# A change to a kernel

A Trainium2 kernel in raw Bass. Each change is traced through the code before it is run; then its result is given, and at the end why.

## The inputs

From the reference program:

~~~python
kernel_name = 'mk_cond_resid_d4_seqx_r4_c012d0'
~~~

The reference program's inputs, by name, type and shape:

~~~text
x: float32 [64, 64, 512]
itok_B_0_15: int32 [64]
itok_B_0_6: int32 [64]
itok_Bx257_0_4111: int32 [64, 257]
itok_B_37_3939: int32 [64]
itok_B_0_7: int32 [64]
fside_8xS_0: float32 [8, 64]
L0_cond_W: float32 [16, 512, 512]
L0_cond_b: float32 [16, 512]
L1_cond_W: float32 [512, 512]
L1_cond_A: float32 [8, 16, 512]
L1_cond_Bm: float32 [8, 512, 16]
L1_cond_scalings: float32 [8]
L2_cond_Wq: float32 [512, 512]
L2_cond_Wk: float32 [256, 512]
L2_cond_Wv: float32 [256, 512]
L2_cond_Wo: float32 [512, 512]
L2_cond_q_norm_scale: float32 [64]
L2_cond_k_norm_scale: float32 [64]
L2_cond_k_blocks: float32 [4112, 4, 16, 64]
L2_cond_v_blocks: float32 [4112, 4, 16, 64]
L3_cond_weights: float32 [8, 64, 64]
~~~

## The kernel

This version passes the check below. Parts that the changes do not touch are left out, as marked.

~~~python
import concourse.bass as bass
from concourse import mybir
from contextlib import ExitStack
F32 = mybir.dt.float32
F32R = mybir.dt.float32r
I32 = mybir.dt.int32
ALU = mybir.AluOpType
ACT = mybir.ActivationFunctionType
AX = mybir.AxisListType
NB, T, D = 64, 64, 512
P = 128
DC = D // P
NP = NB // 2
NE, NA, RANK, NS = 16, 8, 16, 8
H, G, HD = 8, 4, 64
GP = G // 2
# ... lines 17 to 19 left out
KVD = 2 * G * HD
# ... lines 21 to 42 left out
KV_EARLY = 4
PACE = 3
PV_INCS = 1
WARM, WARM_X, WARM_T, WARM_Q, WARM_KEYS = 9, 6, 6, 24, 26
OWN = P
BANK = 512
S0 = (0, 3 * BANK - NK, NK, 3 * BANK - 2 * NK)
PLACE = (0, 1, 3, 2)
XT0 = 4 * DC * D
ROT0 = XT0 + 2 * DC * P
TAB0 = ROT0 + 3 * 12 * HD
CS0 = TAB0 + 2 * 2 * 4 * 32
def build(nc, a):
    ctx = ExitStack()
    with ctx:
        def sb(name, shape, dt=F32, scope=ctx):
            return scope.enter_context(nc.sbuf_tensor(name, shape, dt))
        def sem(name):
            return ctx.enter_context(nc.semaphore(name))
# ... lines 62 to 68 stand in the diff
        ident = sb("ident", [P, P])
        iota = sb("iota", [P, WIN])
        gains = sb("gains", [P, 2, 4, 32])
        reals = sb("reals", [P, REALS])
        fcols, mrow, run_row, scaling = (reals[:, c0:c1] for c0, c1 in zip(REAL_COLS, REAL_COLS[1:]))
        gain_in = reals[:, REAL_COLS[4]:].rearrange("p (w d) -> p w d", w=2)
        numbers = sb("numbers", [P, 1 + NB], I32)
        own_len, kvl_row = numbers[:, 0:1], numbers[:, 1:]
        ids_sb = sb("ids_sb", [1, 4, NB], I32)
        neg_half = sb("neg_half", [P, 12])
        first_key = sb("first_key", [P, NB])
        odd_i = sb("odd_i", [P, NB], I32)
        odd = sb("odd", [P, NB])
        beyond = sb("beyond", [P, NB])
        idx = sb("idx", [P, NB, 4], I32)
        scol = sb("scol", [P, 24])
        icol = sb("icol", [P, 16], I32)
        win_i = sb("win_i", [P, 2, WSLOT], I32)
        win_f = sb("win_f", [P, 2, WSLOT])
# ... lines 88 to 104 left out
        ring = sb("ring", [P, KV_SLOTS * 3 * KVD])
# ... lines 106 to 111 left out
        x_in = sb("x_in", [P, 2, D])
        bias_in = sb("bias_in", [P, 2, D])
        xb = x_in
        x1 = sb("x1", [P, 2, D])
        x2 = sb("x2", [P, 2, D])
        sq = sb("sq", [P, 12, HD])
        ss = sb("ss", [P, 2, 12])
        rms = sb("rms", [P, 2, 12])
        q_rot = sb("q_rot", [P, 2, D])
        kv_out = sb("kv_out", [P, 2, KVD])
        q_t = sb("q_t", [P, 2, 2, DC, T])
        stage = sb("stage", [P, DC * (2 * D + KVD)])
        w1_stage = stage[:, 0:DC * D].rearrange("p (c n) -> p c n", c=DC)
        wqkv_stage = stage[:, DC * D:].rearrange("p (c n) -> p c n", c=DC)
        wo_stage = w1_stage
        tok_row = stage[:, 0:NRUN * BLK].rearrange("p (r o) -> p r o", o=BLK)
        with ExitStack() as first:
            w1_hi, w1_lo = (sb(n, [P, DC, D], F32R, first) for n in ("w1_hi", "w1_lo"))
            wqkv_hi, wqkv_lo = (sb(n, [P, DC, D + KVD], F32R, first) for n in ("wqkv_hi", "wqkv_lo"))
# ... lines 131 to 137 stand in the diff
            x1t_hi, x1t_lo, x2t_hi, x2t_lo = (sb(n, [P, DC, P], F32R, first) for n in ("x1t_hi", "x1t_lo", "x2t_hi", "x2t_lo"))
        q_in = sb("q_in", [P, 4, GP, P])
        wo_hi, wo_lo = (sb(n, [P, DC, D], F32R) for n in ("wo_hi", "wo_lo"))
        kt = sb("kt", [P, 2, GP, T + NK])
        big = sb("big", [P, 2 * 2 * G * NK])
        sm = big[:, 0:2 * G * NK].rearrange("p (s g n) -> p s g n", s=2, g=G)
        prob = big[:, 2 * G * NK:].rearrange("p (s n) -> p s n", s=2)
        mask = sb("mask", [P, 2, T + NK])
        neg_max = sb("neg_max", [P, 2, G])
        row_sum = sb("row_sum", [P, 2, G])
        recip = sb("recip", [P, 2, G])
        pt = sb("pt", [P, 2, 2, 2, P])
        pt2 = sb("pt2", [P, 2, P])
        ot_hi, ot_lo = (sb(n, [P, 2, DC, P], F32R) for n in ("ot_hi", "ot_lo"))
        x2_in, x3, x4 = x_in, bias_in, x1
        bd = sb("bd", [P, 2, P])
        sbias = sb("sbias", [P, 2, 1])
        banks = ctx.enter_context(nc.psum_tensor("banks", [P, 8 * BANK], F32))
        ps = [banks[:, BANK * i:BANK * (i + 1)] for i in range(8)]
        ps_l0, ps_t2, ps_t3, ps_t1, ps_q, ps_kv, ps_la, ps_l1 = ps
        ps_s = [banks[:, n:n + NK] for n in S0]
        ps_kt, ps_pt, ps_pt2, ps_x = ps[3], ps[4:6], ps[6][:, 0:GP * P], ps[7]
        ps_o = [ps[4 + p][:, 0:P] for p in range(GP)]
        o_view = banks[:, 4 * BANK:6 * BANK].rearrange("p (g n) -> p g n", g=GP)[:, :, 0:P].rearrange("p g (c t) -> p g c t", t=T)
# ... lines 162 to 169 left out
        rows_ready, idx_t, idx_ready = sem("rows_ready"), sem("idx_t"), sem("idx_ready")
        ld_in = [sem(f"ld_in{i}") for i in range(2)]
        ld_xt = [sem(f"ld_xt{i}") for i in range(2)]
        ld_w0 = [sem(f"ld_w0{i}") for i in range(4)]
        ld_first, ld_rope = sem("ld_first"), sem("ld_rope")
        l0_done, t1_done, la_done, h_done = sem("l0_done"), sem("t1_done"), sem("la_done"), sem("h_done")
        t2_done, qkv_done, t3_done = sem("t2_done"), sem("qkv_done"), sem("t3_done")
        x1_ready, x2_ready = sem("x1_ready"), sem("x2_ready")
        ld_pb = [sem(f"ld_pb{i}") for i in range(2)]
        pa_ready, pb_hi_ready, pb_ready, pb_set = sem("pa_ready"), sem("pb_hi_ready"), sem("pb_ready"), sem("pb_set")
        xa_hi_ready, xa_ready = sem("xa_hi_ready"), sem("xa_ready")
        ss_ready, ab_ready = sem("ss_ready"), sem("ab_ready")
        wo_hi_ready, wo_lo_ready, othi_ready = sem("wo_hi_ready"), sem("wo_lo_ready"), sem("othi_ready")
        w_hi_ready, w1_lo_ready, wqkv_lo_ready = sem("w_hi_ready"), sem("w1_lo_ready"), sem("wqkv_lo_ready")
        x1hi_ready, x1lo_ready, x2hi_ready, x2lo_ready = (sem(n) for n in ("x1hi_ready", "x1lo_ready", "x2hi_ready", "x2lo_ready"))
        x1t_ready, qt_ready, sqv_ready = sem("x1t_ready"), sem("qt_ready"), sem("sqv_ready")
        xb_ready, tab_ready, rms_a, rms_ready = sem("xb_ready"), sem("tab_ready"), sem("rms_a"), sem("rms_ready")
        rot_sum, rot_ready = sem("rot_sum"), sem("rot_ready")
        kv_done, sqk_ready, v_ready, k_last, q_last = (sem(n) for n in ("kv_done", "sqk_ready", "v_ready", "k_last", "q_last"))
# ... lines 189 to 195 stand in the diff
        s_shared, s_done, kt_done, pt_done, pv_done = sem("s_shared"), sem("s_done"), sem("kt_done"), sem("pt_done"), sem("pv_done")
        wo_done, l3_done = sem("wo_done"), sem("l3_done")
        ld_mask = sem("ld_mask")
        mask_ready, sm_ready, recip_ready = sem("mask_ready"), sem("sm_ready"), sem("recip_ready")
        pt0_ready, pt1_ready, pt2_ready, ot_ready = sem("pt0_ready"), sem("pt1_ready"), sem("pt2_ready"), sem("ot_ready")
        x3_ready, x4_ready = sem("x3_ready"), sem("x4_ready")
        e_ready, kt_ready, prob_ready = sem("e_ready"), sem("kt_ready"), sem("prob_ready")
        st_out = [sem(f"st_out{i}") for i in range(2)]
        SMALL_DMAS = 2
        IN_DMAS = 5
        TOK_PARTS = 4
        PAIR_DMAS = 5
        def loop(eng, step, slots, first, end, last):
            for n in range(first):
                step(n, n // slots, n % slots)
            with eng.Fori(first // slots, last // slots) as j:
                for s in range(slots):
                    step(j * slots + s, j, s)
            for n in range(last, end):
# ... lines 215 to 218 left out
        def on(n, lag, count):
            return not isinstance(n, int) or 0 <= n - lag < count
        def wait(eng, semaphore, value):
            if not isinstance(value, int) or value > 0:
                eng.wait_ge(semaphore, value)
# ... lines 224 to 230 left out
        def _(sp):
# ... lines 232 to 234 left out
            def load_in(k, j, s):
# ... lines 236 to 238 left out
                sp.dma_start(xt[:, s, :, :], a["xt"][bass.ds(k, 1)].rearrange("o p c t -> (o p) c t")).then_inc(ld_xt[s], 16)
                for h in range(2):
                    e = sp.value_load(ids_sb[0:1, 0, bass.ds(k * 2 + h, 1)], min_val=0, max_val=NE - 1)
                    sp.dma_start(w0[:, 2 * s + h, :], a["w0"][bass.ds(e, 1)].rearrange("o p n -> (o p) n")).then_inc(
                        ld_w0[2 * s + h], 16)
                    if h == 0:
                        sp.dma_start(x_in[:, s, :], a["x"][bass.ds(k, 1)].rearrange("o p d -> (o p) d")).then_inc(ld_in[s], 16)
                    sp.dma_start(bias_in[T * h:T * h + T, s, :], a["b0"][bass.ds(e, 1)].rearrange(
                        "o d -> (o d)").partition_broadcast(T)).then_inc(ld_in[s], 16)
                    p0 = sp.value_load(ids_sb[0:1, 2, bass.ds(k * 2 + h, 1)], min_val=0, max_val=NSLOT * BLK - T)
                    sp.dma_start(cs[T * h:T * h + T, s, :], a["rope"][bass.ds(p0, T), :]).then_inc(ld_in[s], 16)
            def load_first():
                half = DC * D // 2
                expert = []
                for h in range(2):
                    expert.append(sp.value_load(ids_sb[0:1, 0, h:h + 1], min_val=0, max_val=NE - 1))
                    sp.dma_start(w0[:, h, 0:half], a["w0"][bass.ds(expert[h], 1), :, 0:half].rearrange("o p n -> (o p) n")).then_inc(
                        ld_first, 16)
                for h in range(2):
                    sp.dma_start(w0[:, h, half:], a["w0"][bass.ds(expert[h], 1), :, half:].rearrange("o p n -> (o p) n")).then_inc(
                        ld_w0[h], 16)
                sp.dma_start(x_in[:, 0, :], a["x"][0]).then_inc(ld_in[0], 16)
                for h in range(2):
                    sp.dma_start(bias_in[T * h:T * h + T, 0, :], a["b0"][bass.ds(expert[h], 1)].rearrange(
# ... lines 263 to 269 left out
                for h in range(2):
                    p0 = sp.value_load(ids_sb[0:1, 2, h:h + 1], min_val=0, max_val=NSLOT * BLK - T)
                    sp.dma_start(cs[T * h:T * h + T, 0, :], a["rope"][bass.ds(p0, T), :]).then_inc(ld_rope, 16)
            load_first()
            load_in(1, 0, 1)
            def phase_one(k, j, s):
                if on(k, 0, NP):
                    load_in(k, j, s)
                if on(k, 3, NP):
                    t = (s + 1) % 2
                    sp.wait_ge(x2_ready, k - 2)
                    sp.dma_start(x2_dram[bass.ds(k - 3, 1)].rearrange("o p d -> (o p) d"), x2[:, t, :]).then_inc(st_x2[t], 16)
                if on(k, 4, NP):
# ... lines 283 to 288 left out
                    sp.dma_start(new_rows[bass.ds((k - 4) * P, P), :], kv_out[:, s, :]).then_inc(st_kv[s], 16)
# ... lines 290 to 299 left out
            sp.dma_start(blk_row[:, :], blk_dram.rearrange("b n -> (b n)").partition_broadcast(P)).then_inc(runs_loaded, 16)
            sp.wait_ge(w1_lo_ready, 1)
            sp.wait_ge(wqkv_lo_ready, 2)
            n = NB // TOK_PARTS
            for i in range(TOK_PARTS):
                sp.dma_start(tok_row[:, n * RUNS * i:n * RUNS * (i + 1), :].rearrange("p r o -> p (r o)"),
                             tok_dram[n * i:n * (i + 1), :].rearrange("b n -> (b n)").partition_broadcast(P)).then_inc(runs_loaded, 16)
                phase_one(6 + i, 3 + i // 2, i % 2)
            with sp.Fori(5, NP // 2) as j:
                for s in range(2):
                    phase_one(j * 2 + s, j, s)
            sp.wait_ge(merged_ready, 1)
            sp.dma_start(wo_stage, a["wo"]).then_inc(ld_wo, 16)
            for k in range(NP, NP + 4):
                phase_one(k, k // 2, k % 2)
            for s in range(2):
                sp.wait_ge(st_q[s], (NP // 2 - s) * 16)
                sp.wait_ge(st_x2[s], NP // 2 * 16)
            sp.wait_ge(pool_set, 3)
# ... lines 319 to 335 stand in the diff
                        sp.wait_ge(x4_ready, k + 1 + i)
                        sp.dma_start(a["out"][bass.ds(k, 1), :, n0:n1].rearrange("o p d -> (o p) d"), x4[:, t, n0:n1]).then_inc(st_out[t], 16)
                if s % 2 == 0 and on(b, 2, NB):
                    k, t = (b // 2 if isinstance(b, int) else j * 2 + s // 2) - 1, 1 - s // 2
                    wait(sp, x4_ready, k - 1)
                    sp.dma_start(x2_in[:, t, :], x2_dram[bass.ds(k, 1)].rearrange("o p d -> (o p) d")).then_inc(ld_pair[t], 16)
                    for h in range(2):
                        u = sp.value_load(ids_sb[0:1, 1, bass.ds(k * 2 + h, 1)], min_val=0, max_val=NS - 1)
                        sp.dma_start(bd[T * h:T * h + T, t, T * h:T * h + T],
                                     a["w3"][bass.ds(u, 1)].rearrange("o c d -> (o c) d")).then_inc(ld_pair[t], 16)
                        sp.dma_start(sbias[T * h:T * h + T, t, :],
                                     a["b3"][bass.ds(u, 1)].rearrange("o d n -> (o d) n")).then_inc(ld_pair[t], 16)
            loop(sp, phase_two, 4, 8, NB + 6, NB - 4)
            for t in range(2):
                sp.wait_ge(st_out[t], (NP // 2 + (len(COLUMN_PARTS) - 1 if t == (NP - 1) % 2 else 0)) * 16)
                sp.wait_ge(st_kv[t], NP // 2 * 16)
            sp.wait_ge(writer_stored, 48)
            sp.wait_ge(none_stored, 16)
        @block.gpsimd
        def _(pool):
            nc.gpsimd.memset(none_i[:, :], NONE).then_inc(pool_set, 1)
            nc.gpsimd.memset(neg_half[:, :], -0.5).then_inc(pool_set, 1)
            nc.gpsimd.memset(pair_b[:, :, :], 0.0).then_inc(pb_set, 1)
            nc.gpsimd.memset(pair_a[:, :, :, :, ROLE_ROWS:], 0.0).then_inc(pb_set, 1)
            pool.wait_ge(win_idx_ready, 1)
            for w in range(2):
                pool.indirect_dma_start(out=win_i[:, w, :], out_offset=None, in_=a["windows"],
                                        in_offset=bass.IndirectOffsetOnAxis(ap=icol[:, 4 + w:5 + w], axis=0)).then_inc(win_loaded, 16)
            def store_writers():
                pool.wait_ge(none_stored, 16)
                pool.wait_ge(merged_ready, 1)
                for m in range(3):
                    n = P if m < 2 else NB
                    pool.indirect_dma_start(out=writer, out_offset=bass.IndirectOffsetOnAxis(ap=wr_idx[0:n, m:m + 1], axis=0),
                                            in_=merged_i[0:n, m, :], in_offset=None,
                                            bounds_check=NBLK - 1, oob_is_err=False).then_inc(writer_stored, 16)
            def load_writers(w0, w1):
                pool.wait_ge(writer_stored, 48)
                pool.wait_ge(cols_i, 1)
                for w in range(w0, min(w1, WHALF)):
                    pool.indirect_dma_start(out=table_i[:, w, :], out_offset=None, in_=writer,
                                            in_offset=bass.IndirectOffsetOnAxis(ap=win_both[:, w:w + 1], axis=0)).then_inc(
                                                table_loaded, 16)
            def sum_x_bias(k, j, s):
                pool.wait_ge(ld_in[s], IN_DMAS * 16 * (j + 1) - (2 * 16 if isinstance(s, int) and s == 0 else 0))
                nc.gpsimd.tensor_tensor(xb[:, s, :], x_in[:, s, :], bias_in[:, s, :], ALU.add).then_inc(xb_ready, 1)
            SIDE = {PREP_STEP + 3 * MERGE_PARTS: store_writers}
            for n in range(3):
                SIDE[PREP_STEP + 3 * MERGE_PARTS + 1 + n] = lambda n=n: load_writers(4 * n, 4 * n + 4)
            def phase_one(k, j, s):
                if on(k, 2, NP):
                    pool.wait_ge(ss_ready, k - 1)
                    nc.gpsimd.tensor_tensor(rms[:, s, :], ss[:, s, :], neg_half[:, :], ALU.pow).then_inc(rms_ready, 1)
                    pool.wait_ge(ab_ready, k - 1)
                    wait(pool, rot_ready, k - 2)
                    nc.gpsimd.tensor_tensor(rot[:, :, :], rot_a[:, :, :], rot_b[:, :, :], ALU.add).then_inc(rot_sum, 1)
                    pool.wait_ge(rot_sum, k - 1)
                    pool.wait_ge(rms_ready, k - 1)
                    wait(pool, t3_done, k - 3)
                    wait(pool, st_kv[s], 16 * (j - 1))
                    nc.gpsimd.tensor_tensor(q_rot[:, s, :].rearrange("p (g d) -> p g d", d=HD), rot[:, 0:8, :],
                                            rms[:, s, 0:8].unsqueeze(2).to_broadcast([P, 8, HD]), ALU.mult)
                    nc.gpsimd.tensor_tensor(kv_out[:, s, 0:256].rearrange("p (g d) -> p g d", d=HD), rot[:, 8:12, :],
# ... lines 399 to 406 stand in the diff
                        pool.wait_ge(ld_rope, 2 * 16)
# ... lines 408 to 413 stand in the diff
            pool.wait_ge(gains_ready, 1)
            def gather_old(b):
                s = b % KV_SLOTS
                if b >= KV_SLOTS:
                    pool.wait_ge(pv_done, PV_INCS * (b - KV_SLOTS + 1))
                if s == ROT0 // (3 * KVD) and b < KV_SLOTS:
                    pool.wait_ge(q_last, 1)
                n = b - KV_AHEAD - PACE + 1
                if n >= 0:
                    pool.wait_ge(s_done, G * n + 2)
                pool.indirect_dma_start(out=kv[:, s, 0:PAIR, :].rearrange("p c n -> p (c n)"), out_offset=None, in_=old_pairs,
                                        in_offset=bass.IndirectOffsetOnAxis(ap=idx[:, b, 0:1], axis=0)).then_inc(g_old[s], 16)
            def gather_first():
                pool.wait_ge(idx_ready, 1)
                pool.wait_ge(l0_done, NP)
                for b in range(KV_EARLY):
                    gather_old(b)
            SIDE[NP - 1] = gather_first
            loop(pool, phase_one, 2, 4, NP + 1, PREP_STEP)
# ... lines 433 to 437 left out
            pool.wait_ge(h_done, NP)
# ... lines 439 to 443 left out
            def gather_new(b):
                s = b % KV_SLOTS
                n = b - PACE
                if n == 0:
                    pool.wait_ge(s_done, G)
                if n > 0:
                    pool.wait_ge(pt_done, 3 * n)
                pool.indirect_dma_start(out=kv[0:OWN, s, 2, :], out_offset=None, in_=new_rows,
                                        in_offset=bass.IndirectOffsetOnAxis(ap=idx[0:OWN, b, 3:4], axis=0)).then_inc(g_new[s], 16)
                pool.wait_ge(g_old[s], 16 * (b // KV_SLOTS + 1))
                for c in range(2):
                    if n >= 0 and c == 0:
                        pool.wait_ge(kt_done, 2 * n + 4)
                    if n == -1 and c == 1:
                        pool.wait_ge(s_done, 1)
                    if n >= 0 and c == 1:
                        pool.wait_ge(prob_ready, G * n + 2)
                    pool.indirect_dma_start(out=kv[:, s, c, :], out_offset=None, in_=new_rows,
                                            in_offset=bass.IndirectOffsetOnAxis(ap=idx[:, b, 1 + c:2 + c], axis=0),
# ... lines 463 to 471 left out
        def _(pe):
# ... lines 473 to 475 left out
            def warm_up(count):
                for _ in range(count):
                    nc.tensor.matmul(ps_l1[:, 0:P], none_i[:, 0:P].bitcast(F32), none_i[:, P:2 * P].bitcast(F32), start=True, stop=True)
# ... lines 479 to 562 left out
            def phase_one(k, j, s):
# ... lines 564 to 589 left out
                if not (isinstance(k, int) and k == 1):
                    project_inputs(k, s)
                if on(k, 2, NP):
                    transpose_queries(k, s)
                if isinstance(k, int) and k == NP:
                    pe.wait_ge(x1_ready, NP)
                    keep_warm(WARM_Q)
                if on(k, 0, NP):
                    if isinstance(k, int) and k < 2:
                        adapt_down(k, s)
                    wait(pe, x2_ready, k)
                    if isinstance(k, int) and k == 0:
                        pe.wait_ge(w_hi_ready, 1)
                        pe.wait_ge(w1_lo_ready, 1)
                    pe.wait_ge(x1hi_ready, k + 1)
                    pe.wait_ge(x1lo_ready, k + 1)
                    for x_part, w_part in ((x1t_hi, w1_hi), (x1t_hi, w1_lo), (x1t_lo, w1_hi)):
                        for c in range(DC):
                            nc.tensor.matmul(ps_l1[:, :], x_part[:, c, :], w_part[:, c, :],
# ... lines 609 to 615 stand in the diff
            pe.wait_ge(ab_ready, NP)
            pe.wait_ge(sqv_ready, NP)
            pe.wait_ge(qt_ready, NP)
            own_kt = ps_kt[:, 0:T + NK].rearrange("p (n t) -> p n t", t=T)[:, 0::5, :]
            def transpose_keys(b, j, s, p):
                if p == 0:
                    pe.wait_ge(g_old[s], 16 * (j + 1))
                    pe.wait_ge(g_new[s], 48 * (j + 1))
                wait(pe, kt_ready, 2 * b + p)
                for c in range(2):
                    nc.tensor.transpose(ps_kt[:, T + c * P:T + (c + 1) * P], kv[:, s, c, p * P:(p + 1) * P], ident[:, :])
                last = nc.tensor.transpose(own_kt, kv[:, s, 2, p * P:(p + 1) * P], ident[:, :])
                last.then_inc(kt_done, 1)
            keep_warm(WARM_KEYS)
            for p in range(GP):
                transpose_keys(0, 0, 0, p)
            def phase_two(b, j, s):
                r = (s - 1) % KV_SLOTS
                first_half, second_half = s % 2 == 1 and on(b, 3, NB), s % 2 == 0 and on(b, 4, NB)
# ... lines 635 to 641 stand in the diff
                        r0, k0 = HD * (g % 2), T * (1 - PLACE[g] % 2)
                        return nc.tensor.matmul(banks[:, S0[g] + n0:S0[g] + n1], q_in[r0:r0 + HD, s % 4, g // 2, :],
                                                kt[r0:r0 + HD, s % 2, g // 2, k0 + n0:k0 + n1], start=True, stop=True)
                    piece(2, BANK - NK, NK).then_inc(s_shared, 1)
                    piece(1, 0, NK).then_inc(s_done, 1)
                    piece(0, 0, NK).then_inc(s_done, 1)
                    piece(3, P, NK)
                    piece(2, 0, BANK - NK).then_inc(s_done, 1)
                    pe.wait_ge(s_shared, b + 1)
                    piece(3, 0, P).then_inc(s_done, 1)
                def transpose_probs():
                    pe.wait_ge(prob_ready, G * b)
                    wait(pe, pt2_ready, b - 1)
                    for p in range(GP):
                        last = nc.tensor.transpose(ps_pt2[:, p * P:(p + 1) * P], prob[:, r % 2, (5 * p + 2) * P:(5 * p + 3) * P], ident[:, :])
                    last.then_inc(pt_done, 1)
                    wait(pe, ot_ready, b - 1)
                    for p, copied in ((0, pt0_ready), (1, pt1_ready)):
                        wait(pe, copied, b - 1)
# ... lines 661 to 665 left out
                def values():
# ... lines 667 to 669 left out
                    for p in range(GP):
                        for c in range(2):
                            for q in range(2):
                                v0 = G * HD + (2 * p + q) * HD
                                nc.tensor.matmul(ps_o[p][HD * q:HD * q + HD, :], kv[:, r, c, v0:v0 + HD], pt[:, p, PLACE[2 * p + q] % 2, c, :],
                                                 start=(c == 0), stop=False, skip_group_check=True)
                    for q in range(2):
                        for p in range(GP):
                            v0, e = G * HD + (2 * p + q) * HD, PLACE[2 * p + q] % 2
# ... lines 679 to 723 left out
        def _(act):
# ... lines 725 to 728 left out
            def take_adapters(k, s):
                for h in range(2):
                    n = act.value_load(ids_sb[0:1, 3, bass.ds(k * 2 + h, 1)], min_val=0, max_val=NA - 1)
                    act.dma_start(pair_b[T * h:T * h + ROLE_ROWS, s, :], a["lb"][bass.ds(n, 1)].rearrange("o q d -> (o q) d")).then_inc(
                        ld_pb[s], 16)
                    last = nc.scalar.activation(
                        pair_a[:, s, h, :, 0:ROLE_ROWS].rearrange("p c (q r) -> p c q r", r=RANK),
                        lora_a[:, :, bass.ds(n * RANK, RANK)].unsqueeze(2).to_broadcast([P, DC, ROLES, RANK]), ACT.Copy,
                        scale=scaling[:, bass.ds(n, 1)])
                last.then_inc(pa_ready, 1)
            def round_adapters(k, j, s):
                act.wait_ge(ld_pb[s], 2 * 16 * (j + 1))
                wait(act, pb_ready, k)
                nc.scalar.activation(pair_b_hi[:, :], pair_b[:, s, :], ACT.Copy, scale=fcols[:, BPART:BPART + 1]).then_inc(pb_hi_ready, 1)
            act.wait_ge(ld_ids, 16)
            act.wait_ge(ld_small, 2 * 16)
            act.wait_ge(pb_set, 2)
            act.wait_ge(ld_la, 16)
            for k in range(2):
                take_adapters(k, k)
            round_adapters(0, 0, 0)
            def copy_queries(k, j, s):
                act.wait_ge(t3_done, k - 1)
                wait(act, st_q[s], 16 * j - 16)
                nc.scalar.activation(q_t[:, s, :, :, :], ps_t3[:, :].rearrange("p (c h t) -> p h c t", c=DC, h=2),
# ... lines 754 to 761 stand in the diff
                    act.wait_ge(t2_done, k)
                    wait(act, qkv_done, k - 1)
                    nc.scalar.activation(x2t_hi[:, :, :].rearrange("p c t -> p (c t)"), ps_t2[:, :], ACT.Copy).then_inc(x2hi_ready, 1)
                if on(k, 0, NP):
                    act.wait_ge(t1_done, k + 1)
                    wait(act, h_done, k)
                    nc.scalar.activation(x1t_hi[:, :, :].rearrange("p c t -> p (c t)"), ps_t1[:, :], ACT.Copy).then_inc(x1hi_ready, 1)
                    nc.scalar.activation(x1t[:, :, :].rearrange("p c t -> p (c t)"), ps_t1[:, :], ACT.Copy).then_inc(x1t_ready, 1)
                if on(k, 0, NP):
# ... lines 771 to 776 stand in the diff
                if isinstance(k, int) and k == 0:
                    act.wait_ge(ld_wkv, 2 * 16)
                    nc.scalar.activation(wqkv_hi[:, :, D:], wqkv_stage[:, :, D:], ACT.Copy).then_inc(w_hi_ready, 1)
                if isinstance(k, int) and k == NP:
                    act.wait_ge(kv_done, 1)
                    act.wait_ge(ss_ready, k - 1)
                    nc.scalar.activation(sq[:, 8:12, :].rearrange("p g d -> p (g d)"), ps_kv[:, 0:256], ACT.Square).then_inc(sqk_ready, 1)
                    act.wait_ge(st_kv[r], 16 * (j - 1 + s))
                    nc.scalar.activation(kv_out[:, r, 256:512], ps_kv[:, 256:512], ACT.Copy).then_inc(v_ready, 1)
                    act.wait_ge(qkv_done, k)
                    nc.scalar.activation(sq[:, 0:8, :].rearrange("p g d -> p (g d)"), ps_q[:, :], ACT.Square).then_inc(sqv_ready, 1)
                    copy_queries(k, j, s)
                    store_queries(k, s)
                elif on(k, 1, NP):
                    act.wait_ge(qkv_done, k)
                    wait(act, ss_ready, k - 1)
                    nc.scalar.activation(sq[:, 0:8, :].rearrange("p g d -> p (g d)"), ps_q[:, :], ACT.Square)
                    nc.scalar.activation(sq[:, 8:12, :].rearrange("p g d -> p (g d)"), ps_kv[:, 0:256], ACT.Square)
                    wait(act, st_kv[r], 16 * (j - 1 + s))
                    nc.scalar.activation(kv_out[:, r, 256:512], ps_kv[:, 256:512], ACT.Copy).then_inc(sqv_ready, 1)
# ... lines 797 to 804 stand in the diff
            act.wait_ge(ld_wo, 16)
            act.wait_ge(h_done, NP)
            act.wait_ge(qkv_done, NP)
            nc.scalar.activation(wo_hi[:, :, :], wo_stage, ACT.Copy).then_inc(wo_hi_ready, 1)
            phase_one(NP + 1, (NP + 1) // 2, (NP + 1) % 2)
            def copy_keys(b, s, p):
                act.wait_ge(kt_done, 2 * b + p + 1)
                wait(act, s_done, G * b - G if not isinstance(b, int) or b >= 2 else 0)
                nc.scalar.activation(kt[:, s % 2, p, :], ps_kt[:, 0:T + NK], ACT.Copy).then_inc(kt_ready, 1)
            for p in range(GP):
                copy_keys(0, 0, p)
            def phase_two(b, j, s):
                def exps(g):
                    act.wait_ge(sm_ready, G * b + g + 1)
                    wait(act, pt_done, 3 * b - 3)
                    nc.scalar.activation(prob[:, s % 2, PLACE[g] * NK:(PLACE[g] + 1) * NK], sm[:, s % 2, g, :], ACT.Exp, bias=neg_max[:, s % 2, g:g + 1],
                                         scale=-1.0, accum_out=row_sum[:, s % 2, g:g + 1]).then_inc(e_ready, 1)
                def copy_second():
                    act.wait_ge(pt_done, 3 * b)
                    wait(act, pv_done, b - 1)
                    nc.scalar.activation(pt[:, 1, :, :, :].rearrange("p q c t -> p (q c t)"), ps_pt[1][:, :], ACT.Copy).then_inc(pt1_ready, 1)
                def copy_own():
                    act.wait_ge(pt_done, 3 * b - 2)
                    nc.scalar.activation(pt2[:, :, :].rearrange("p q t -> p (q t)"), ps_pt2[:, 0:GP * P], ACT.Copy).then_inc(pt2_ready, 1)
# ... lines 829 to 831 left out
                early = 1 if s % 2 == 1 or ramp else G
# ... lines 833 to 840 left out
                if on(b, 0, NB):
                    for g in range(early, G):
# ... lines 843 to 845 left out
                if on(b, 1, NB):
# ... lines 847 to 850 left out
                    nc.scalar.activation(ot_hi[:, ((s - 1) % 4) // 2, :, T * h:T * h + T].rearrange("p (g c) t -> p g c t", g=GP),
# ... lines 852 to 854 left out
        def _(dve):
# ... lines 856 to 864 left out
            link(V.tensor_scalar(icol[:, 2:3], own_len, float(WIN), 0.0, ALU.subtract, ALU.max))
# ... lines 866 to 879 left out
            link(V.tensor_scalar(tmp1[:, :], mrow[:, :], scol[:, 3:4], None, ALU.subtract))
# ... lines 881 to 883 left out
            for h in range(2):
                link(V.tensor_scalar(xa_parts[T * h:T * h + T, T - T * h:P - T * h], mrow[T * h:T * h + T, 0:T], 0.0, None, ALU.mult))
# ... lines 886 to 889 left out
            link(V.tensor_tensor(first_key[:, :], first_key[:, :], odd[:, :], ALU.subtract))
# ... lines 891 to 937 left out
            def shift_rows(part):
                for i in range(3 * part, min(3 * part + 3, BITS - 1)):
# ... lines 940 to 942 left out
                    link(V.tensor_tensor(shifted[:, 0:size], src[:, 2 ** n:2 ** n + size], src[:, 0:size], ALU.subtract))
                    link(V.scalar_tensor_tensor(dst[:, 0:size], shifted[:, 0:size], bits[:, n:n + 1], src[:, 0:size], ALU.mult, ALU.add))
                if part == 2:
                    link(V.tensor_tensor(shifted[:, 0:T], rows[0][:, WIN - 1:NK - 1], rows[0][:, WIN:NK], ALU.subtract))
# ... lines 947 to 976 left out
                    out = kv_out[:, r, 0:256] if w else q_rot[:, r, :]
                    V.tensor_tensor(out.rearrange("p (g d) -> p g d", d=HD), rot[:, g0:g1, :],
                                    rms[:, r, g0:g1].unsqueeze(2).to_broadcast([P, n, HD]), ALU.mult).then_inc(k_last if w else q_last, 1)
                V.tensor_copy(scol[:, 7:8], scol[:, 3:4]).then_inc(ab_ready, 1)
            SIDE = {2: take_tables, ROW_STEP: make_rows, NP - 1: take_indices}
            for part in range(3):
                SIDE[ROW_STEP + 1 + part] = lambda part=part: shift_rows(part)
            for m in range(3):
                for part in range(MERGE_PARTS):
                    SIDE[PREP_STEP + MERGE_PARTS * m + part] = lambda m=m, part=part: merge_runs(m, part)
            def add_x1(k, s):
                dve.wait_ge(l0_done, k + 1)
                dve.wait_ge(xb_ready, k + 1)
                wait(dve, t1_done, k - 1)
                wait(dve, x2_ready, k - 1)
                V.tensor_tensor(x1[:, s, :], ps_l0[:, :], xb[:, s, :], ALU.add).then_inc(x1_ready, 1)
            def split_x2(k):
                dve.wait_ge(x2hi_ready, k)
                V.tensor_tensor(x2t_lo[:, :, :].rearrange("p c t -> p (c t)"), ps_t2[:, :],
# ... lines 996 to 1003 stand in the diff
                                wqkv_hi[:, :, D * i:D * i + D].bitcast(F32), ALU.subtract).then_inc(wqkv_lo_ready, 1)
            def phase_one(k, j, s):
                r = 1 - s
                if isinstance(k, int) and k == 1:
                    split_x2(k)
                    split_inputs(1)
                if on(k, 0, NP):
                    add_x1(k, s)
                if isinstance(k, int) and k == 0:
                    dve.wait_ge(w_hi_ready, 1)
                    V.tensor_tensor(w1_lo[:, :, :], w1_stage, w1_hi[:, :, :].bitcast(F32), ALU.subtract).then_inc(w1_lo_ready, 1)
                if on(k, 1, NP) and not (isinstance(k, int) and k == 1):
                    split_x2(k)
                if on(k, 0, NP):
                    dve.wait_ge(x1t_ready, k + 1)
                    V.tensor_tensor(x1t_lo[:, :, :], x1t[:, :, :], x1t_hi[:, :, :].bitcast(F32), ALU.subtract).then_inc(x1lo_ready, 1)
                if isinstance(k, int) and k in SIDE:
                    SIDE[k]()
                if on(k, 0, NP):
                    dve.wait_ge(xa_hi_ready, k + 1)
                    wait(dve, h_done, k)
                    for h in range(2):
# ... lines 1026 to 1031 stand in the diff
                    rotate_last(k, r)
                elif on(k, 1, NP):
                    dve.wait_ge(sqv_ready, k)
                    wait(dve, rms_ready, k - 2)
                    V.tensor_reduce(ss[:, r, :], sq[:, :, :], AX.X, ALU.add).then_inc(rms_a, 1)
                    dve.wait_ge(rms_a, k)
                    V.tensor_scalar(ss[:, r, :], ss[:, r, :], 1.0 / HD, EPS, ALU.mult, ALU.add).then_inc(ss_ready, 1)
                    dve.wait_ge(tab_ready, k)
                    wait(dve, rot_sum, k - 1)
                    for w, src, g0, n in ((0, ps_q, 0, 8), (1, ps_kv, 8, 4)):
                        u = src[:, 0:n * HD].rearrange("p (g d) -> p g d", d=HD)
                        t = tab[:, r, w, :, :]
                        V.tensor_tensor(rot_a[:, g0:g0 + n, :], u, t[:, 0:2, :].rearrange("p f n -> p (f n)").unsqueeze(1).to_broadcast(
                            [P, n, HD]), ALU.mult)
                        V.tensor_tensor(rot_b[:, g0:g0 + n, 0:32], u[:, :, 32:64], t[:, 2, :].unsqueeze(1).to_broadcast([P, n, 32]), ALU.mult)
                        last = V.tensor_tensor(rot_b[:, g0:g0 + n, 32:64], u[:, :, 0:32], t[:, 3, :].unsqueeze(1).to_broadcast([P, n, 32]),
                                               ALU.mult)
                    last.then_inc(ab_ready, 1)
                if on(k, 0, NP):
                    dve.wait_ge(h_done, k + 1)
# ... lines 1052 to 1059 stand in the diff
                wait(dve, sm_ready, G * b - G)
                V.tensor_copy(mask[:, s % 2, NK - 1:NK], beyond[:, bass.ds(b, 1)])
                V.tensor_scalar(mask[:, s % 2, T:NK - 1], iota[:, 0:WIN - 1], first_key[:, bass.ds(b, 1)], BIG,
                                ALU.is_lt, ALU.mult).then_inc(mask_ready, 1)
            dve.wait_ge(wo_hi_ready, 1)
            for c in range(DC):
                V.tensor_tensor(wo_lo[:, c, :], wo_stage[:, c, :], wo_hi[:, c, :].bitcast(F32), ALU.subtract).then_inc(wo_lo_ready, 1)
            dve.wait_ge(ld_late, 16)
            dve.wait_ge(ld_mask, 4 * 16)
            make_mask(0, 0)
            def phase_two(b, j, s):
                def copy_first():
                    dve.wait_ge(pt_done, 3 * b - 1)
                    wait(dve, pv_done, b - 1)
                    V.tensor_copy(pt[:, 0, :, :, :].rearrange("p q c t -> p (q c t)"), ps_pt[0][:, :]).then_inc(pt0_ready, 1)
                def split_outputs():
                    dve.wait_ge(othi_ready, b)
                    h, t = (s - 1) % 2, ((s - 1) % 4) // 2
                    o_lo, o_hi = (o[:, t, :, T * h:T * h + T].rearrange("p (g c) t -> p g c t", g=GP) for o in (ot_lo, ot_hi))
                    V.tensor_tensor(o_lo, o_view, o_hi.bitcast(F32), ALU.subtract).then_inc(ot_ready, 1)
                added, finished = s % 2 == 0 and on(b, 4, NB), s % 2 == 1 and on(b, 5, NB)
                pair, pair_s = (b // 2 if isinstance(b, int) else j * 2 + s // 2) - 2, s // 2
                def masked(g):
                    dve.wait_ge(s_done, G * b + G)
                    wait_alone(dve, "dve", e_ready, G * b + g - 2 * G + 1)
# ... lines 1085 to 1112 left out
                if on(b, 0, NB):
                    dve.wait_ge(e_ready, G * b + G)
                    wait(dve, prob_ready, G * b - G)
                    V.reciprocal(recip[:, s % 2, :], row_sum[:, s % 2, :]).then_inc(recip_ready, 1)
                    dve.wait_ge(recip_ready, b + 1)
                    for g in range(G):
# ... lines 1119 to 1125 left out
def kernel(x, itok_B_0_15, itok_B_0_6, itok_Bx257_0_4111, itok_B_37_3939, itok_B_0_7, fside_8xS_0, L0_cond_W, L0_cond_b,
# ... lines 1127 to 1138 left out
    wq = np.asarray(L2_cond_Wq).reshape(GP, 2, 2, HD, DC, P).transpose(5, 4, 0, 2, 1, 3)
    wo = np.asarray(L2_cond_Wo).reshape(D, GP, 2, 2, HD).transpose(2, 4, 1, 3, 0)
    kvrows = np.concatenate([np.asarray(t).transpose(0, 2, 1, 3).reshape(NBLK * BLK, G * HD)
                             for t in (L2_cond_k_blocks, L2_cond_v_blocks)], axis=1)
    arrays = {
# ... lines 1144 to 1153 left out
        "wk": A(np.asarray(L2_cond_Wk).reshape(G * HD, DC, P).transpose(2, 1, 0)),
        "wv": A(np.asarray(L2_cond_Wv).reshape(G * HD, DC, P).transpose(2, 1, 0)),
# ... lines 1156 to 1189 left out
    aps = {n: nc.dram_tensor("in_" + n, v.shape, mybir.dt.from_np(v.dtype), kind="ExternalInput").ap() for n, v in arrays.items()}
    aps["out"] = nc.dram_tensor("out", (NP, P, D), F32, kind="ExternalOutput").ap()
# ... lines 1192 to 1194 left out
~~~

## The check

Each version is built for the chip and then run in the instruction-level simulator with its race detector on. The run must end, and the outputs must be finite and agree with the reference within bounds. A version can fail by a data race, a semaphore race, a deadlock, NaN or inf, wrong values, a read of memory that it has not written, or a refusal by the build. The simulator fills memory that was never written with NaN and refuses most reads of bytes that still belong to an earlier tile. The race detector takes semaphore waits and drains, with what follows from them, as order. Queue order serves between TensorE's matmuls and transposes, except in the row-tile case below; on another engine it does not order a compute instruction's write after an earlier compute instruction's read, whatever the distance. It also counts as data races, when nothing orders them, two engines on one PSUM bank and 32-partition quadrant, reads included; two matmuls from different row tiles of one tiling mode into one bank and quadrant; and two Pool instructions in which different Q7 cores both read or both write the same 16 partitions, the cores being counted from each operand's start partition. A wait on an engine's compute instruction covers its earlier compute instructions. Most reads of SBUF or PSUM bytes last written under another tensor's name are refused, padding included.

## Change 1, to the kernel above

~~~diff
--- before.py
+++ after.py
@@ -62,7 +62,7 @@
         old_pairs = a["kvrows"].rearrange("(q r) n -> q (r n)", r=PAIR)
         new_rows = nc.dram_tensor("new_rows", (NB * T, KVD), F32).ap()
         x2_dram = nc.dram_tensor("x2_dram", (NP, P, D), F32).ap()
-        q_dram = nc.dram_tensor("q_dram", (NB, P, GP * P), F32).ap()
+        q_dram = nc.dram_tensor("q_dram", (NP, P, 2 * GP * P), F32).ap()
         writer = nc.dram_tensor("writer", (NBLK, BLK), I32).ap()
         tok_dram = nc.dram_tensor("tok_dram", (NB, RUNS * BLK), F32).ap()
         blk_dram = nc.dram_tensor("blk_dram", (NB, RUNS), F32).ap()
@@ -131,7 +131,8 @@
             lora_a = sb("lora_a", [P, DC, P], F32, first)
             pair_a = sb("pair_a", [P, 2, 2, DC, T], F32, first)
             pair_b = sb("pair_b", [P, 2, D], F32, first)
-            pair_b_hi, pair_b_parts = (sb(n, [P, D], F32R, first) for n in ("pair_b_hi", "pair_b_parts"))
+            pair_b_hi = sb("pair_b_hi", [P, D], F32R, first)
+            pair_b_parts = sb("pair_b_parts", [P, 2, D], F32R, first)
             xa_hi = sb("xa_hi", [P, T], F32R, first)
             xa_parts = sb("xa_parts", [P, P], F32R, first)
             x1t = sb("x1t", [P, DC, P], F32, first)
@@ -189,7 +190,7 @@
         st_x2 = [sem(f"st_x2{i}") for i in range(2)]
         st_kv = [sem(f"st_kv{i}") for i in range(2)]
         st_q = [sem(f"st_q{i}") for i in range(2)]
-        ld_q = [sem(f"ld_q{i}") for i in range(4)]
+        ld_q = [sem(f"ld_q{i}") for i in range(2)]
         ld_pair = [sem(f"ld_pair{i}") for i in range(2)]
         g_old = [sem(f"g_old{i}") for i in range(KV_SLOTS)]
         g_new = [sem(f"g_new{i}") for i in range(KV_SLOTS)]
@@ -319,17 +320,16 @@
             for s in range(2):
                 sp.dma_start(mask[:, s, 0:T], a["own"]).then_inc(ld_mask, 16)
                 sp.dma_start(mask[:, s, NK:], a["own"]).then_inc(ld_mask, 16)
-            def load_queries(b, s):
-                wait(sp, s_done, b * G - 3 * G if not isinstance(b, int) or b >= 4 else 0)
-                if isinstance(b, int) and b == NB - 2:
+            def load_queries(k, t):
+                if isinstance(k, int) and k == NP - 1:
                     sp.wait_ge(st_q[1], NP // 2 * 16)
-                sp.dma_start(q_in[:, s, :, :].rearrange("p g m -> p (g m)"),
-                             q_dram[bass.ds(b, 1)].rearrange("o p n -> (o p) n")).then_inc(ld_q[s], 16)
-            for b in range(2):
-                load_queries(b, b)
+                sp.dma_start(q_in[:, 2 * t:2 * t + 2, :, :].rearrange("p h g m -> p (h g m)"),
+                             q_dram[bass.ds(k, 1)].rearrange("o p n -> (o p) n")).then_inc(ld_q[t], 16)
+            load_queries(0, 0)
             def phase_two(b, j, s):
-                if on(b, -2, NB):
-                    load_queries(b + 2, (s + 2) % 4)
+                if s % 2 == 0 and on(b, -2, NB):
+                    wait(sp, s_done, G * b)
+                    load_queries((b // 2 if isinstance(b, int) else j * 2 + s // 2) + 1, 1 - s // 2)
                 if s % 2 == 0 and on(b, 6, NB):
                     k, t = (b // 2 if isinstance(b, int) else j * 2 + s // 2) - 3, 1 - s // 2
                     for i, (n0, n1) in enumerate(COLUMN_PARTS if is_last(k) else WHOLE):
@@ -399,8 +399,6 @@
                                             rms[:, s, 8:12].unsqueeze(2).to_broadcast([P, 4, HD]), ALU.mult).then_inc(rot_ready, 1)
                 if isinstance(k, int) and k == 2:
                     sum_x_bias(2, 1, 0)
-                if on(k, -1, NP) and not (isinstance(k, int) and k == 1):
-                    sum_x_bias(k + 1, j + s, 1 - s)
                 if on(k, 0, NP):
                     wait(pool, ab_ready, k - 1)
                     if isinstance(k, int) and k == 0:
@@ -408,6 +406,8 @@
                     nc.gpsimd.tensor_tensor(tab[:, s, :, :, :].rearrange("p w f n -> p w (f n)"),
                                             gains[:, :, :, :].rearrange("p w f n -> p w (f n)"),
                                             cs[:, s, :].unsqueeze(1).to_broadcast([P, 2, P]), ALU.mult).then_inc(tab_ready, 1)
+                if on(k, -1, NP) and not (isinstance(k, int) and k == 1):
+                    sum_x_bias(k + 1, j + s, 1 - s)
                 if isinstance(k, int) and k in SIDE:
                     SIDE[k]()
             sum_x_bias(0, 0, 0)
@@ -609,7 +609,7 @@
                                              start=(c == 0 and x_part is x1t_hi and w_part is w1_hi), stop=False)
                     pe.wait_ge(xa_ready, k + 1)
                     pe.wait_ge(pb_ready, k + 1)
-                    nc.tensor.matmul(ps_l1[:, :], xa_parts[:, :], pair_b_parts[:, :], start=False, stop=True).then_inc(h_done, 1)
+                    nc.tensor.matmul(ps_l1[:, :], xa_parts[:, :], pair_b_parts[:, s, :], start=False, stop=True).then_inc(h_done, 1)
             loop(pe, phase_one, 2, 4, NP + 2, NP - 2)
             pe.wait_ge(idx_ready, 1)
             pe.wait_ge(x2_ready, NP)
@@ -635,7 +635,7 @@
                 pair = (b // 2 if isinstance(b, int) else j * (KV_SLOTS // 2) + s // 2) - (1 if s % 2 else 2)
                 pair_s = (s // 2 + s % 2) % 2
                 def scores():
-                    pe.wait_ge(ld_q[s % 4], 16 * (j * 2 + s // 4 + 1))
+                    pe.wait_ge(ld_q[s // 2 % 2], 16 * (j * 2 + s // 4 + 1))
                     wait(pe, sm_ready, G * b)
                     pe.wait_ge(kt_ready, 2 * b + 2)
                     def piece(g, n0, n1):
@@ -754,8 +754,8 @@
                                      ACT.Copy).then_inc(qt_ready, 1)
             def store_queries(k, s):
                 act.wait_ge(qt_ready, k - 1)
-                act.dma_start(q_dram[bass.ds(k * 2 - 4, 2)].rearrange("h p n -> p h n"),
-                              q_t[:, s, :, :, :].rearrange("p h c t -> p h (c t)")).then_inc(st_q[s], 16)
+                act.dma_start(q_dram[bass.ds(k - 2, 1)].rearrange("o p n -> (o p) n"),
+                              q_t[:, s, :, :, :].rearrange("p h c t -> p (h c t)")).then_inc(st_q[s], 16)
             def phase_one(k, j, s):
                 r = 1 - s
                 if on(k, 1, NP):
@@ -771,6 +771,8 @@
                     act.wait_ge(la_done, k + 1)
                     wait(act, xa_ready, k)
                     nc.scalar.activation(xa_hi[:, :], ps_la[:, 0:T], ACT.Copy, scale=fcols[:, XPART:XPART + 1]).then_inc(xa_hi_ready, 1)
+                if on(k, -1, NP):
+                    round_adapters(k + 1, j + s, 1 - s)
                 if isinstance(k, int) and k == 0:
                     act.wait_ge(ld_wq, 16)
                     nc.scalar.activation(wqkv_hi[:, :, 0:D], wqkv_stage[:, :, 0:D], ACT.Copy).then_inc(w_hi_ready, 1)
@@ -797,8 +799,6 @@
                 if on(k, 2, NP) and not (isinstance(k, int) and k == NP):
                     copy_queries(k, j, s)
                     store_queries(k, s)
-                if on(k, -1, NP):
-                    round_adapters(k + 1, j + s, 1 - s)
                 if on(k, -2, NP):
                     take_adapters(k + 2, s)
             loop(act, phase_one, 2, 4, NP + 1, NP - 2)
@@ -996,8 +996,8 @@
                                 x2t_hi[:, :, :].rearrange("p c t -> p (c t)").bitcast(F32), ALU.subtract).then_inc(x2lo_ready, 1)
             def split_adapters(k, s):
                 dve.wait_ge(pb_hi_ready, k + 1)
-                wait(dve, h_done, k)
-                V.tensor_tensor(pair_b_parts[:, :], pair_b[:, s, :], pair_b_hi[:, :].bitcast(F32), ALU.subtract).then_inc(pb_ready, 1)
+                wait(dve, h_done, k - 1)
+                V.tensor_tensor(pair_b_parts[:, s, :], pair_b[:, s, :], pair_b_hi[:, :].bitcast(F32), ALU.subtract).then_inc(pb_ready, 1)
             def split_inputs(i):
                 dve.wait_ge(w_hi_ready, 2 + i)
                 V.tensor_tensor(wqkv_lo[:, :, D * i:D * i + D], wqkv_stage[:, :, D * i:D * i + D],
@@ -1026,6 +1026,8 @@
                         t0, t1 = T * h, T * h + T
                         last = V.tensor_tensor(xa_parts[t0:t1, t0:t1], ps_la[t0:t1, 0:T], xa_hi[t0:t1, :].bitcast(F32), ALU.subtract)
                     last.then_inc(xa_ready, 1)
+                if on(k, -1, NP):
+                    split_adapters(k + 1, r)
                 if isinstance(k, int) and k == 0:
                     split_inputs(0)
                 if isinstance(k, int) and k == NP:
@@ -1052,8 +1054,6 @@
                     wait(dve, t2_done, k - 1)
                     wait(dve, st_x2[s], 16 * j)
                     V.tensor_tensor(x2[:, s, :], ps_l1[:, :], x1[:, s, :], ALU.add).then_inc(x2_ready, 1)
-                if on(k, -1, NP):
-                    split_adapters(k + 1, r)
             split_adapters(0, 0)
             loop(dve, phase_one, 2, 4, NP + 2, PREP_STEP)
             def make_mask(b, s):
~~~

### Trace

1. Hunks in order, facts only.
 - `q_dram` becomes (NP, P, 2·GP·P), one row block per pair.
 - `pair_b_parts` becomes [P, 2, D], two slots.
 - `ld_q` has 2 semaphores instead of 4.
 - SP `load_queries` moves a pair into two `q_in` slots, with a new `s_done` wait.
 - Pool `sum_x_bias(k + 1)` moves behind the `tab` product.
 - The PE matmul reads `pair_b_parts[:, s, :]`.
 - PE `scores` waits on `ld_q[s // 2 % 2]`.
 - ACT `store_queries` writes one pair block.
 - ACT `round_adapters(k + 1, ...)` moves up behind `xa_hi`.
 - DVE `split_adapters` waits `h_done, k - 1`, writes a slot, and moves up behind `xa_ready`.

2. Query layout. `q_t[:, s]` is h=2, c=4, t=64, which is 512 contiguous floats. `q_dram[k-2]` is [128, 512]. `q_in[:, 2t:2t+2]` is h=2, GP=2, 128, again 512. So h lands in slot 2t+h, with c·64+t equal to g·128+m. PE reads slot `s % 4`: batch 5 is pair 2, h=1, and should sit in slot 2·0+1 = 1; 5 % 4 = 1. The shapes and values agree.

3. Which pairs and slots does SP load? `load_queries(0, 0)` runs first. At b=0: pair 1, t=1. b=2: pair 2, t=0. In the middle, j=5, s=2 gives b=22, pair 12, t=0. At b=60 (static, since the loop's last is 60): pair 31, t=1, and `isinstance(k, int) and k == NP - 1` fires the `st_q[1]` wait for 256. At b=62, `on(62,-2,64)` is false. All 32 pairs are loaded. Before phase two SP waited `st_q[0]` ≥ 256 and `st_q[1]` ≥ 240, so every pair below 31 is stored.

4. Is a `q_in` slot overwritten while PE reads it? Pair b/2+1 replaces pair b/2−1, that is batches b−2 and b−1. `scores` increments `s_done` four times a batch, and the final `piece(3, 0, P)` comes after all others. `wait(sp, s_done, G * b)` at b=4 asks for 16, the end of batch 3; pair 3 replaces pair 1, batches 2 and 3. It covers exactly the readers.

5. `ld_q` counts. The old form `16 * (j * 2 + s // 4 + 1)` equals 16·(b//4+1), so PE steps in eights. With pairs, t = (b//2) % 2 = `s // 2 % 2`, and pair k is load number k//2+1 = b//4+1 on that semaphore. Batch 13: pair 6, t=0, fourth load, value 64. The next load on the same semaphore is issued only after `s_done` shows both batches passed their wait, so two loads never share the count.

6. Can the new SP wait hang? SP step b waits for scores of b−1, whose queries came at SP step b−4 at the latest for even b. PE step b+2 needs the load of SP step b, which sits behind SP step b−2's `x4_ready`. That is pair (b−2)/2−3, finished by DVE at step b−3. Everything points backwards. `bd` for pair p is loaded at step 2p+2, behind scores of 2p+1; the second half runs at PE step 2p+4. No cycle forms.

7. `pair_b_parts` slots. `split_adapters(k+1, r)` writes slot (k+1)%2, last read by the matmul of pair k−1, which raises `h_done` to k. The call's `wait(dve, h_done, k - 1)` with argument k+1 waits for k. For k=0 the values are −1 and 0 and are skipped, both slots being fresh. PE reads slot `s` = k%2 after `pb_ready` ≥ k+1. The order is complete, and the F32R dtype is unchanged.

8. `pair_b_hi` still has one buffer. `round_adapters(k+1)` waits `pb_ready` ≥ k+1, the DVE subtraction of pair k having read it. That happens in DVE step k−1, so ACT step k can meet it. DVE step k then needs `pb_hi_ready` k+2 from ACT step k. First trip: `round_adapters(0)`, `split_adapters(0, 0)`, `round_adapters(1)` in step 0, then `split_adapters(1)`; no circle.

9. `take_adapters(k+2, s)` overwrites `pair_b[:, s]`. Its readers are `round_adapters(k)` and `split_adapters(k)`. The moved `round_adapters(k+1)` still precedes it in the step and waits `pb_ready` k+1, which itself follows `pb_hi_ready` k+1. `pair_a` is guarded by `la_done, k + 1` earlier in the step.

10. Did anyone lean on the old, later position? `pb_ready` and `pb_hi_ready` now cover less. PE waits `xa_ready, k + 1` beside `pb_ready, k + 1`; that covers DVE step k−1 whole and, through `xa_hi_ready`, ACT step k−1 whole, at least as much as before. After DVE step k, the next DVE work is `add_x1` (readers awaited separately), then `split_x2`, which waits `x2hi_ready` and so covers ACT step k. ACT guards `sq` by `ss_ready`, `x2t_hi` by `qkv_done`, and `x1t` by `h_done`. Nothing printed is lost.

11. Pool order. `tab(k)` reads `cs[:, s]`, loaded under `ld_in[s]`, and needs `sum_x_bias(k)` before it. Step 0 has the `ld_rope` wait; `sum_x_bias(1)` runs in step 0, `sum_x_bias(2)` at the head of step 2, and later ones a step earlier. The order of `xb_ready` increments stays 0,1,2,3. The delayed sum sits behind `ab_ready, k - 1`, which Pool already waits for in its k ≥ 2 block. A `tab_ready` wait used for reloading slot s still follows `sum_x_bias` of that pair. SP's waits in `load_in` are left out, but for the old slot contents no needed coverage shrinks.

12. Space and reuse. Growth is 2048 bytes in the `first` scope, to about 76.5 KB against about 64.6 KB for the later tensors. The total cannot be formed because tensors are left out. `ot_lo` and `bd` now lie over `pair_b_parts`; its last reader raises `h_done` to NP, and Pool waits `h_done, NP` after its loop, while SP waits `pool_set` 3 before phase two. `q_in` still lies over `w1_hi` alone.

13. Weighing: no fault was found on any printed line. The riskiest new access is the pair load into `q_in`, closed by `wait(sp, s_done, G * b)`; next is the slot write closed by `wait(dve, h_done, k - 1)`. The remaining doubt is the unseen space total and hidden waits. The forecast is that the version passes.

Verdict before the run: it passes the check (chance of passing: 88 in 100).

### Result

The version passed the check. It also gave the right result on a Trainium2 chip.

## Why change 1 passed

A near version failed with a data race:

~~~text
RaceCondition: Single-core race (core 0)
READ(ring) without proper synchronization with prior op WRITE(ring) that updates ld_in0 to 96, but this READ only waited on ld_in0 >= 48. The prior op is SDMA packets on HWDGE queue of SP (qSPDynamicHW) engines 0,1,2,3,4,5,6,7,8,9,10,11,12,13,14,15 (#29 on engine 0).
Prior Instruction I-243 :  SP DMACopy out=[dt.float32@ring_set+12032:[[12288, 64], [1, 128]], R64[SP_bcreg0_lo:SP_bcreg0_hi]] in=[dt.float32@in_rope_set:R[SP_tmp_241][[128, 64], [1, 128]], R64[SP_bcreg0_lo:SP_bcreg0_hi]] queue=qSPDynamicHW mode=Copy oob_is_err=True cce_op=AluOpType.bypass single_packet=False ant_dge_precooked=False  update:S[ld_in0]+=16
[cut]
~~~

From that version to this one:

~~~diff
--- before.py
+++ after.py
@@ -398,4 +398,6 @@
                     nc.gpsimd.tensor_tensor(kv_out[:, s, 0:256].rearrange("p (g d) -> p g d", d=HD), rot[:, 8:12, :],
                                             rms[:, s, 8:12].unsqueeze(2).to_broadcast([P, 4, HD]), ALU.mult).then_inc(rot_ready, 1)
+                if isinstance(k, int) and k == 2:
+                    sum_x_bias(2, 1, 0)
                 if on(k, 0, NP):
                     wait(pool, ab_ready, k - 1)
@@ -405,6 +407,4 @@
                                             gains[:, :, :, :].rearrange("p w f n -> p w (f n)"),
                                             cs[:, s, :].unsqueeze(1).to_broadcast([P, 2, P]), ALU.mult).then_inc(tab_ready, 1)
-                if isinstance(k, int) and k == 2:
-                    sum_x_bias(2, 1, 0)
                 if on(k, -1, NP) and not (isinstance(k, int) and k == 1):
                     sum_x_bias(k + 1, j + s, 1 - s)
~~~

The place most easily broken is the Pool read of `cs[:, s, :]` in the `tab` product. It has no `ld_in` wait of its own. Pair 0 has the `ld_rope` wait; for every later pair the `wait_ge` inside an earlier `sum_x_bias` of the same pair orders it behind the rope load.

The change moves `sum_x_bias(k + 1, ...)` behind `tab`. That is safe because this call serves the next pair. For pair 2 the order comes from `sum_x_bias(2, 1, 0)`, which stays ahead of `tab` and waits for 5·16·2 − 32 = 128.

The near version differs only in placing that call behind `tab`. At k = 2 the slot-0 read is then covered only by pair 0's wait, 80 − 32 = 48, which is the message's `ld_in0 >= 48`. Slot 0's first load gives 48; pair 2 then adds `x_in` 64, `bias_in` 80 and rope 96. The last is the message's write from `in_rope_set`; the second rope half brings 128. The message names the write; the reader is `tab` by this count.

The rule comes from the message and the Trainium skill's DMA page: only the full count shows that the data has landed.

The query side holds by `wait(sp, s_done, G * b)`, and the adapter slot by `wait(dve, h_done, k - 1)`. The near version on a chip: not run.

The trace in hindsight. Step 11 decided the Pool order: `tab(k)` "needs `sum_x_bias(k)` before it". One phrase there is false: "`sum_x_bias(2)` at the head of step 2". The call follows the whole `if on(k, 2, NP)` block and stands directly before the block that holds `tab`. Step 10's "the next DVE work is `add_x1`" also fails for step 1, where `split_x2(1)` and `split_inputs(1)` come first, and for step `NP`, which has no `add_x1`; `split_x2` still brings the `x2hi_ready` wait there, so the conclusion stands. Step 13 named the `q_in` load as riskiest and did not mention the Pool order; the near version's failure lay in that order.

The other counts recompute: pair 12 at b = 22, 16 at b = 4, 64 for batch 13, 2048 bytes of growth, 76,544 against 64,616 bytes.

Step 5's stride of eight rests on the left-out `KV_SLOTS`, step 11's reload wait on left-out `load_in` lines, step 12's `pool_set` 3 on left-out Pool lines. The build settles the doubt about space; the simulator run found no race from the hidden waits.

To carry over. When a call that contains a semaphore wait is moved past another instruction on the same engine, list which later reads depend on that wait and check the count for each pair, including the specially placed one at the start of the loop.
